# A change to a kernel

A Trainium2 kernel in Tile. Each change is traced through the code before it is run; then its result is given, and at the end why.

## The inputs

From the reference program:

~~~python
kernel_name = 'mk_sandwich_d1_jaxref_r8_37dac5'
~~~

The reference program's inputs, by name, type and shape:

~~~text
L0_attn_x: float32 [2, 1024, 128]
L0_attn_gamma_in: float32 [128]
L0_attn_Wq: float32 [128, 1024]
L0_attn_Wk: float32 [128, 1024]
L0_attn_Wv: float32 [128, 1024]
L0_attn_gnn_w: float32 [2, 64, 64]
L0_attn_gnn_b: float32 [2, 64]
L0_attn_lin_w: float32 [64, 64]
L0_attn_lin_b: float32 [64]
L0_attn_Wo: float32 [1024, 128]
L0_attn_gamma_out: float32 [128]
L0_ffn_wqkv: float32 [2, 128, 1536]
L0_ffn_q_scale: float32 [2, 64]
L0_ffn_k_scale: float32 [2, 64]
L0_ffn_wo: float32 [2, 512, 128]
L0_ffn_ln_g: float32 [2, 128]
L0_ffn_ln_b: float32 [2, 128]
L0_ffn_w1: float32 [2, 128, 682]
L0_ffn_b1: float32 [2, 682]
L0_ffn_w2: float32 [2, 341, 128]
L0_ffn_b2: float32 [2, 128]
~~~

## The kernel

This version passes the check below. Parts that the changes do not touch are left out, as marked.

~~~python
from contextlib import ExitStack
import concourse.bass as bass
import concourse.tile as tile
from concourse import mybir
from concourse.masks import make_identity
# ... lines 6 to 11 stand in the diff
PSUM = bass.MemoryType.PSUM
P = 128
B, N, DIM = 2, 1024, 128
NB = N // P
H1, D = 16, 64
NPAIR = H1 // 2
DEPTH, H2 = 2, 8
INNER = H2 * D
HID = 341
WINDOW = 64
CH = 4
NC_ = NB // CH
TC = CH * P
EPS = 1e-5
NEG = -1e30
HCH = [(0, 128), (128, 128), (256, HID - 256)]
@with_exitstack
def sandwich(
    ctx: ExitStack,
# ... lines 31 to 55 left out
):
    nc = tc.nc
    V, S, G, T = nc.vector, nc.scalar, nc.gpsimd, nc.tensor
    const = ctx.enter_context(tc.tile_pool(name="const", bufs=1))
    small = ctx.enter_context(tc.tile_pool(name="small", bufs=3))
    psS = ctx.enter_context(tc.tile_pool(name="psS", bufs=2, space=PSUM))
    psT = ctx.enter_context(tc.tile_pool(name="psT", bufs=2, space=PSUM))
    psM = ctx.enter_context(tc.tile_pool(name="psM", bufs=2, space=PSUM))
    flip = [0]
    def evac(o, i):
        flip[0] ^= 1
        if flip[0]:
            S.copy(o, i)
        else:
            V.tensor_copy(o, i)
    def bank(pool, name, shape):
        return pool.tile(shape, F32, tag="b", name=name)
    def col(ap):
        return ap.rearrange("(p o) -> p o", o=1)
    def f32(ap):
# ... lines 76 to 83 stand in the diff
    xl = const.tile([P, N], F32R, name="xl")
    x1 = [
# ... lines 86 to 110 stand in the diff
        wp = c1.enter_context(tc.tile_pool(name="wp", bufs=1))
        p1 = c1.enter_context(tc.tile_pool(name="p1", bufs=1))
        p2 = c1.enter_context(tc.tile_pool(name="p2", bufs=2))
        wj = c1.enter_context(tc.tile_pool(name="wj", bufs=1))
        p3 = c1.enter_context(tc.tile_pool(name="p3", bufs=3))
        g_in = wp.tile([P, 1], F32, name="g_in")
        nc.sync.dma_start(g_in, col(gamma_in))
        def weights(name, src, c0, n, k, bufs):
            st = wj.tile([P, n], F32, name=name + "s", bufs=bufs)
            hi = wj.tile([P, n], F32R, name=name + "h", bufs=bufs)
            lo = wj.tile([P, n], F32R, name=name + "l", bufs=bufs)
            nc.sync.dma_start(st, src[:, c0 : c0 + n])
            S.activation(hi, st, AF.Copy, scale=k)
            V.scalar_tensor_tensor(lo, st, k, f32(hi), ALU.mult, ALU.subtract)
            return hi, lo
        def block_diag(name, src):
            t = wp.tile([P, P], F32, name=name)
            G.memset(t, 0.0)
            for e in range(2):
                nc.scalar.dma_start(t[e * D : (e + 1) * D, e * D : (e + 1) * D], src)
# ... lines 131 to 134 left out
        lb = wp.tile([P, 1], F32, name="lb")
# ... lines 136 to 140 left out
        g_out = wp.tile([P, DIM], F32, name="g_out")
        nc.scalar.dma_start(g_out, gamma_out.partition_broadcast(P))
        wo2 = wp.tile([P, NPAIR, DIM], F32, name="wo2_")
        y0 = wp.tile([P, 1], F32, name="y0")
        def out_weights():
            pt = bank(psT, "pt", [P, 4, P])
            T.transpose(pt[:, 0, :], lw, ident)
            lwT = wp.tile([P, P], F32, name="lwT")
            V.tensor_copy(lwT, pt[:, 0, :])
            for g in range(2):
                pw = bank(psM, "pm", [P, 4, P])
                T.matmul(
                    pw.rearrange("p a b -> p (a b)"),
                    lwT,
                    wo_sb[:, g * 4 : g * 4 + 4, :].rearrange("p a b -> p (a b)"),
                    start=True,
                    stop=True,
                )
                V.tensor_copy(wo2[:, g * 4 : g * 4 + 4, :], pw)
            pw = bank(psM, "pm", [P, 512])
            for h in range(NPAIR):
                T.matmul(
                    pw[:, 0:1], wo_sb[:, h, :], lb, start=h == 0, stop=h == NPAIR - 1
# ... lines 164 to 211 stand in the diff
            return 8 * jb + ib if jb < 4 else (7 - jb) * 9 + ib + 1
        count = [0]
        vcur = [None]
        def project(b, hp):
            r = Pair()
            r.b, r.hp = b, hp
            r.Q, r.K1, r.K2 = (
                [p3.tile([P, N], F32R, name=f"{nm_}{e}", tag=nm_) for e in range(2)]
                for nm_ in ("Q", "Kh", "Kl")
            )
            r.LT = [p2.tile([P, 36, P], F32, name=f"LT{e}") for e in range(2)]
            r.Z = p2.tile([P, NB, 2], F32, name="Z")
            r.A = p2.tile([P, NB, 2], F32, name="A")
            def qk(wi, c, hi, lo):
                own = [slice(e * D, (e + 1) * D) for e in range(2)]
                s = slice(c * 512, (c + 1) * 512)
                ps = bank(psM, "pm", [P, 512])
                T.matmul(ps, hi, xh[:, s], start=True, stop=False)
                T.matmul(ps, hi, xl[:, s], start=False, stop=False)
                T.matmul(ps, lo, xh[:, s], start=False, stop=True)
                for e in range(2):
                    o, t = own[e], own[1 - e]
                    if wi == 0:
                        S.copy(r.Q[e][o, s], ps[o, :])
                        V.tensor_tensor(
                            r.Q[e][t, s], ps[o, :], f32(r.Q[e][o, s]), ALU.subtract
                        )
                    else:
                        S.copy(r.K1[e][o, s], ps[o, :])
                        V.tensor_tensor(
                            r.K2[e][o, s], ps[o, :], f32(r.K1[e][o, s]), ALU.subtract
                        )
# ... lines 244 to 251 stand in the diff
                r.V = vcur[0][:, :, (hp % 2) * P : (hp % 2 + 1) * P]
                if hp % 2 == 0:
                    for g in range(NB // 2):
                        pv = bank(psM, "pm", [P, 2, 2 * P])
                        for i in range(2):
                            rows = slice((g * 2 + i) * P, (g * 2 + i + 1) * P)
                            o = pv[:, i, :]
                            T.matmul(o, xh[:, rows], hi, start=True, stop=False)
                            T.matmul(o, xh[:, rows], lo, start=False, stop=False)
                            T.matmul(o, xl[:, rows], hi, start=False, stop=True)
                        evac(vv[:, g * 2 : g * 2 + 2, :], pv)
                        yield
                else:
                    for g in range(NB // 2):
                        yield
                for c in range(2):
                    qk(1, c, *wk_)
                    yield
                    qk(0, c, *wq_)
                    yield
            return r, steps()
        def scores(r, e, ib):
            w = (ib + 1) * P
            ps = bank(psS, "ps_s", [P, 2, 512])
            for c in range((w + 511) // 512):
                n = min(512, w - c * 512)
                s = slice(c * 512, c * 512 + n)
                lhs = r.Q[e][:, ib * P : w]
                T.matmul(ps[:, c, :n], lhs, r.K2[e][:, s], start=True, stop=False)
                T.matmul(ps[:, c, :n], lhs, r.K1[e][:, s], start=False, stop=True)
            flat = ps.rearrange("p a b -> p (a b)")
            dg = flat[:, ib * P : w]
            V.tensor_tensor(dg, dg, masks_sb[:, 2, :], ALU.add)
            nm = small.tile([P, 1], F32, name="nm")
# ... lines 286 to 292 stand in the diff
        def flip_blocks(r, e, ib, ex):
            w = (ib + 1) * P
            junk = p1.tile([P, P], F32, name="junk")
            V.scalar_tensor_tensor(
                junk,
                ex[:, ib * P : w],
                1.0,
                ident,
                ALU.mult,
                ALU.mult,
                accum_out=r.A[:, ib, e : e + 1],
            )
            for j0 in range(0, ib + 1, 4):
# ... lines 306 to 309 left out
                pt = bank(psT, "pt", [P, 4, P])
                for i, j in enumerate(js):
                    T.transpose(pt[:, i, :], ex[:, j * P : (j + 1) * P], ident)
                p0 = pos(js[0], ib)
                st = 8 if j0 == 0 else 9
                evac(r.LT[e][:, p0 : p0 + st * (n - 1) + 1 : st, :], pt[:, :n, :])
        def spread(r, c, F, pv, j0, j1):
            for jb in range(j0, j1):
# ... lines 318 to 320 left out
                for e in range(2):
                    hd = slice(e * D, (e + 1) * D)
                    q0 = pos(jb, i0)
# ... lines 324 to 333 left out
        def graph(r, l, aggT, F, dst, c):
# ... lines 335 to 341 left out
            pg = bank(psM, "pm", [P, 4, P])
# ... lines 343 to 351 left out
        def self_loops(r, c):
            for e in range(2):
                p0, st = (0, 9) if c == 0 else (8, 8)
# ... lines 355 to 364 left out
        def layers(r, before):
# ... lines 366 to 369 left out
            V.reciprocal(r.rdeg, r.rdeg)
            r.oT = []
            r.f1 = p1.tile([P, NB, P], F32, name="f1")
            f0 = p1.tile([P, NB, P], F32, name="f0")
            def attended(c, pv):
                b4 = slice(4 * c, 4 * c + 4)
                oT = p3.tile([P, 512], F32, name="oT")
                r.oT.append(oT)
                evac(oT, pv)
                cv = p2.tile([P, 4, P], F32, name="cv", bufs=1)
                G.tensor_tensor(
                    eh(cv),
                    eh(r.V[:, b4]),
                    oma[:, b4].unsqueeze(3).to_broadcast([P, 4, 2, D]),
                    ALU.mult,
                )
                self_loops(r, c)
                pt = bank(psT, "pt", [P, 4, P])
                for i in range(4):
                    T.transpose(pt[:, i, :], cv[:, i, :], ident)
                aggT = p2.tile([P, 512], F32, name="aggT")
# ... lines 391 to 397 stand in the diff
            yield 0.45
            if before:
                b_graph, b_rest = before
                yield from b_graph()
            graph(r, 0, aggT, r.V, f0, 0)
            gelu(f0, 0)
            yield 0.48
            pv = bank(psM, "pm", [P, 512])
            yield from spread(r, 1, r.V, pv, 0, 3)
            if before:
                yield from b_rest()
            yield from spread(r, 1, r.V, pv, 3, 8)
            aggT = attended(1, pv)
            yield 0.45
            pv = bank(psM, "pm", [P, 512])
            yield from spread(r, 0, f0, pv, 0, 2)
            graph(r, 0, aggT, r.V, f0, 1)
            gelu(f0, 1)
            yield 0.48
            yield from spread(r, 0, f0, pv, 2, 4)
            aggT = p2.tile([P, 512], F32, name="aggT")
            evac(aggT, pv)
            pv = bank(psM, "pm", [P, 512])
            yield from spread(r, 1, f0, pv, 0, 2)
            graph(r, 1, aggT, f0, r.f1, 0)
            yield 0.48
            yield from spread(r, 1, f0, pv, 2, 8)
            aggT = p2.tile([P, 512], F32, name="aggT")
            evac(aggT, pv)
            def last_graph():
# ... lines 428 to 430 left out
                yield 0.48
            def rest():
                for c in range(2):
                    s = slice(c * 512, (c + 1) * 512)
                    pt = bank(psT, "pt", [P, 4, P])
                    for i in range(4):
                        T.transpose(pt[:, i, :], r.f1[:, 4 * c + i, :], ident)
                    fT = p2.tile([P, 512], F32, name="fT")
                    evac(fT, pt.rearrange("p a b -> p (a b)"))
                    yield 0.45
# ... lines 441 to 447 stand in the diff
                        V.tensor_tensor(y, py, y, ALU.add)
# ... lines 449 to 455 stand in the diff
        out_weights()
        order = [(b, hp) for b in range(B) for hp in range(NPAIR)]
        blk_order = [(e, ib) for e in range(2) for ib in (0, 7, 1, 6, 2, 5, 3, 4)]
        pend, last = None, None
        DELAY = 1
        for k, (b, hp) in enumerate(order):
            r = nxt
# ... lines 463 to 477 stand in the diff
                    while done < WORK * spent / 20.6:
                        w = next(pend, None)
                        if w is None:
                            break
                        done += w
            while waiting:
                flip_blocks(*waiting.pop(0))
            if todo:
                for _ in todo:
                    pass
            if pend:
                for _ in pend:
# ... lines 490 to 758 stand in the diff
    "L0_attn_gamma_out", "L0_ffn_wqkv", "L0_ffn_q_scale", "L0_ffn_k_scale", "L0_ffn_wo",
    "L0_ffn_ln_g", "L0_ffn_ln_b", "L0_ffn_w1", "L0_ffn_b1", "L0_ffn_w2", "L0_ffn_b2",
]
_OUTS = [((B, N, DIM), "float32")]
def _constants():
    import numpy as np
    f = np.float32
    i = np.arange(P)[:, None]
    j = np.arange(P)[None, :]
    q = i % WINDOW
    band = (j >= q) & (j <= q + WINDOW)
    first = band & ((i >= WINDOW) | (j >= WINDOW))
    masks = np.stack([np.where(ok, 0.0, NEG) for ok in (band, first, j <= i)], axis=1)
    half = np.arange(0, D, 2, dtype=f)
    inv = f(1.0) / f(10000.0) ** (half / f(D))
    t = np.arange(N, dtype=f)
    fr = (t[:, None] * inv[None, :]).astype(f).astype(np.float64)
    base = (half + f(0.4 * D)) / f(1.4 * D)
    power = (t - N // 2) / f(WINDOW // 2)
    scale = base[None, :].astype(np.float64) ** power[:, None].astype(np.float64)
# ... lines 779 to 781 left out
    rot = np.stack(
# ... lines 783 to 790 left out
    rot = rot.reshape(NB, P, 4, D).transpose(1, 0, 2, 3)
    return np.ascontiguousarray(masks, dtype=f), np.ascontiguousarray(rot, dtype=f)
def kernel(**inputs):
# ... lines 794 to 799 left out
    masks, rot = _constants()
    arrays, args = {}, []
    for name, a in [(n, inputs[n]) for n in _INS] + [("masks", masks), ("rot", rot)]:
        a = _np.ascontiguousarray(a)
        arrays[f"in_{name}_dram"] = a
        args.append(nc.dram_tensor(f"in_{name}_dram", a.shape, _mybir.dt.from_np(a.dtype), kind="ExternalInput").ap())
    for i, (shape, dtype) in enumerate(_OUTS):
        dt = _mybir.dt.from_np(_np.dtype(dtype))
        args.append(nc.dram_tensor(f"out_{i}_dram", shape, dt, kind="ExternalOutput").ap())
# ... lines 809 to 813 left out
~~~

## The check

Each version is built for the chip and then run in the instruction-level simulator with its race detector on. The run must end, and the outputs must be finite and agree with the reference within bounds. A version can fail by a data race, a semaphore race, a deadlock, NaN or inf, wrong values, a read of memory that it has not written, or a refusal by the build. The simulator fills memory that was never written with NaN and refuses most reads of bytes that still belong to an earlier tile. Tile gives a tile its slot at its first write; tiles of one tag take their slots in the order in which the code first writes them, while other ready work may be reordered; a deadlock over slots is found when the kernel is built.

## Change 1, to the kernel above

~~~diff
--- before.py
+++ after.py
@@ -6,6 +6,7 @@
 from concourse._compat import with_exitstack
 F32 = mybir.dt.float32
 F32R = mybir.dt.float32r
+I32 = mybir.dt.int32
 AF = mybir.ActivationFunctionType
 ALU = mybir.AluOpType
 AX = mybir.AxisListType
@@ -76,8 +77,6 @@
         return ap.bitcast(F32)
     ident = const.tile([P, P], F32, name="ident")
     make_identity(nc, ident)
-    eps = const.tile([P, 1], F32, name="eps")
-    V.memset(eps, EPS)
     masks_sb = const.tile([P, 3, P], F32, name="masks_sb")
     nc.sync.dma_start(masks_sb, masks)
     xh = const.tile([P, N], F32R, name="xh")
@@ -86,25 +85,48 @@
         const.tile([P, NB, DIM], F32, name="x1"),
         f32(xh).rearrange("p (t c) -> p t c", t=NB),
     ]
-    yT = [const.tile([P, N], F32, name=f"y{b}") for b in range(B)]
-    xc = [[yT[b][:, c * TC : (c + 1) * TC] for c in range(NC_)] for b in range(B)]
-    def ln_stats(srcs):
+    X = [const.tile([P, NC_, TC + 2], F32, name=f"X{b}") for b in range(B)]
+    lower, upper = slice(0, D), slice(D, P)
+    last_table = [None]
+    def act(*a, **k):
+        i = S.activation(*a, **k).ins
+        if last_table[0] is not None:
+            tc.add_manual_dep(
+                i,
+                last_table[0].name,
+                mybir.DependencyInfo(
+                    mybir.DependencyClass.NoSync, mybir.DependencyReason.DATA
+                ),
+                reason="table order",
+            )
+        last_table[0] = i
+    def rsqrt(y, x, tmp):
+        V.tensor_scalar(tmp.bitcast(I32), x.bitcast(I32), 1, None, ALU.logical_shift_right)
+        V.tensor_scalar(
+            y.bitcast(I32), tmp.bitcast(I32), -1.0, float(0x5F3759DF), ALU.mult, ALU.add
+        )
+        for _ in range(3):
+            V.tensor_tensor(tmp, y, y, ALU.mult)
+            V.scalar_tensor_tensor(tmp, tmp, -0.5, x, ALU.mult, ALU.mult)
+            V.scalar_tensor_tensor(y, tmp, 1.5, y, ALU.add, ALU.mult)
+    def ln_stats(srcs, twice=False):
         n = len(srcs)
         st = small.tile([P, NB, 6], F32, name="st")
         mv = small.tile([P, NB, 2], F32, name="mv")
         for i, s in enumerate(srcs):
             V.bn_stats(st[:, i, :], s)
             V.bn_aggr(mv[:, i, :], st[:, i, :])
-        rs = small.tile([P, NB], F32, name="rs")
-        S.activation(rs[:, :n], mv[:, :n, 1], AF.Sqrt, bias=eps)
-        V.reciprocal(rs[:, :n], rs[:, :n])
-        return mv, rs
-    def ln(dsts, srcs):
-        mv, rs = ln_stats(srcs)
+        va = small.tile([P, 3, NB], F32, name="va")
+        k, e = (1.0 + EPS, EPS * EPS) if twice else (1.0, EPS)
+        V.tensor_scalar(va[:, 0, :n], mv[:, :n, 1], k, e, ALU.mult, ALU.add)
+        rsqrt(va[:, 1, :n], va[:, 0, :n], va[:, 2, :n])
+        return mv, va[:, 1]
+    def scaled(dst, src, mv, rs, i):
+        V.tensor_scalar(dst, src, mv[:, i, 0:1], rs[:, i : i + 1], ALU.subtract, ALU.mult)
+    def ln(dsts, srcs, twice=False):
+        mv, rs = ln_stats(srcs, twice)
         for i, (d, s) in enumerate(zip(dsts, srcs)):
-            V.tensor_scalar(
-                d, s, mv[:, i, 0:1], rs[:, i : i + 1], ALU.subtract, ALU.mult
-            )
+            scaled(d, s, mv, rs, i)
     def blocks(t):
         return [t[:, i, :] for i in range(t.shape[1])]
     with ExitStack() as c1:
@@ -164,48 +186,58 @@
                 )
             V.tensor_copy(y0, pw[:, 0:1])
         def head(b):
-            t = p3.tile([P, NB, DIM], F32, name="lnx", tag="ex")
-            for i in range(2):
-                s = slice(i * 4, i * 4 + 4)
+            for g in range(NB // 4):
+                t = p3.tile([P, NB, DIM], F32, name="lnx", tag="ex")[:, :4, :]
                 nc.sync.dma_start(
-                    t[:, s, :], x[b, i * 512 : i * 512 + 512].rearrange("(t p) c -> p t c", p=P)
-                )
-            ln(blocks(t), blocks(t))
-            ln(blocks(t), blocks(t))
-            for g in range(NB // 4):
+                    t, x[b, g * 512 : g * 512 + 512].rearrange("(t p) c -> p t c", p=P)
+                )
+                mv, rs = ln_stats(blocks(t), twice=True)
+                yield
+                for i in range(4):
+                    scaled(t[:, i, :], t[:, i, :], mv, rs, i)
                 s = slice(g * 512, (g + 1) * 512)
                 pt = bank(psT, "pt", [P, 4, P])
                 for i in range(4):
-                    T.transpose(pt[:, i, :], t[:, g * 4 + i, :], ident)
+                    T.transpose(pt[:, i, :], t[:, i, :], ident)
                 flat = pt.rearrange("p a b -> p (a b)")
                 S.activation(xh[:, s], flat, AF.Copy, scale=g_in)
                 V.scalar_tensor_tensor(
                     xl[:, s], flat, g_in, f32(xh[:, s]), ALU.mult, ALU.subtract
                 )
+                yield
         def tail(b):
-            y = p3.tile([P, NB, DIM], F32, name="yb", tag="ex")
             for g in range(NB // 4):
+                y = p3.tile([P, NB, DIM], F32, name="yb", tag="ex")
+                t, y = y[:, 4:, :], y[:, :4, :]
+                rows = slice(g * 512, g * 512 + 512)
+                nc.sync.dma_start(t, x[b, rows].rearrange("(t p) c -> p t c", p=P))
                 pt = bank(psT, "pt", [P, 4, P])
                 for i in range(4):
-                    r = slice((g * 4 + i) * P, (g * 4 + i + 1) * P)
-                    T.transpose(pt[:, i, :], yT[b][:, r], ident)
-                S.copy(y[:, g * 4 : g * 4 + 4, :], pt)
-            ln(blocks(y), blocks(y))
-            G.tensor_tensor(
-                y, y, g_out.unsqueeze(1).to_broadcast([P, NB, DIM]), ALU.mult
-            )
-            ln(blocks(y), blocks(y))
-            t = p3.tile([P, NB, DIM], F32, name="xb", tag="ex")
-            nc.sync.dma_start(t, x[b].rearrange("(t p) c -> p t c", p=P))
-            G.tensor_tensor(y, t, y, ALU.add)
-            nc.sync.dma_start(x1[b], y)
-            t = p3.tile([P, NB, DIM], F32, name="lnx1", tag="ex")
-            ln(blocks(t), blocks(y))
-            for c in range(NC_):
+                    T.transpose(pt[:, i, :], X[b][:, g, i * P : (i + 1) * P], ident)
+                mv, rs = ln_stats(blocks(pt))
+                for i in range(4):
+                    scaled(y[:, i, :], pt[:, i, :], mv, rs, i)
+                yield
+                G.tensor_tensor(
+                    y, y, g_out.unsqueeze(1).to_broadcast([P, 4, DIM]), ALU.mult
+                )
+                ln(blocks(y), blocks(y))
+                yield
+                G.tensor_tensor(y, t, y, ALU.add)
+                nc.sync.dma_start(x1[b][:, g * 4 : g * 4 + 4, :], y)
+                ln(blocks(t), blocks(y))
+                yield
                 pt = bank(psT, "pt", [P, CH, P])
                 for i in range(CH):
-                    T.transpose(pt[:, i, :], t[:, c * CH + i, :], ident)
-                evac(xc[b][c], pt.rearrange("p a b -> p (a b)"))
+                    T.transpose(pt[:, i, :], t[:, i, :], ident)
+                flat = pt.rearrange("p a b -> p (a b)")
+                S.copy(X[b][lower, g, 0:TC], flat[lower, :])
+                V.tensor_copy(X[b][upper, g, 1 : TC + 1], flat[upper, :])
+                if g == 0:
+                    G.memset(X[b][upper, 0, 0:1], 0.0)
+                else:
+                    V.tensor_copy(X[b][upper, g, 0:1], X[b][upper, g - 1, TC : TC + 1])
+                yield
         class Pair:
             pass
         def pos(jb, ib):
@@ -244,8 +276,8 @@
                         nc.sync.dma_start(f32(r.K1[e][t, s]), f32(r.K1[e][o, s]))
                         nc.sync.dma_start(f32(r.K2[e][t, s]), f32(r.K2[e][o, s]))
             def steps():
-                wq_ = weights("q", Wq, hp * P, P, D**-0.5, 2)
-                wk_ = weights("k", Wk, hp * P, P, 1.0, 2)
+                wq_ = weights("q", Wq, hp * P, P, D**-0.5, 1)
+                wk_ = weights("k", Wk, hp * P, P, 1.0, 1)
                 if hp % 2 == 0:
                     hi, lo = weights("v", Wv, hp * P, 2 * P, 1.0, 1)
                     vv = vcur[0] = p2.tile([P, NB, 2 * P], F32, name="vv")
@@ -286,7 +318,7 @@
             V.tensor_reduce(nm, flat[:, :w], AX.X, ALU.max, negate=True)
             ex = p3.tile([P, N], F32, name="ex", tag="ex")
             z = r.Z[:, ib, e : e + 1]
-            S.activation(ex[:, :w], flat[:, :w], AF.Exp, bias=nm, accum_out=z)
+            act(ex[:, :w], flat[:, :w], AF.Exp, bias=nm, accum_out=z)
             V.reciprocal(z, z)
             G.tensor_scalar(ex[:, :w], ex[:, :w], z, 1.0, ALU.mult, ALU.mult)
             return ex
@@ -391,7 +423,7 @@
                 V.tensor_tensor(aggT, pt.rearrange("p a b -> p (a b)"), oT, ALU.add)
                 return aggT
             def gelu(t, c):
-                S.activation(t[:, 4 * c : 4 * c + 4], t[:, 4 * c : 4 * c + 4], AF.Gelu)
+                act(t[:, 4 * c : 4 * c + 4], t[:, 4 * c : 4 * c + 4], AF.Gelu)
             pv = bank(psM, "pm", [P, 512])
             yield from spread(r, 0, r.V, pv, 0, 4)
             aggT = attended(0, pv)
@@ -441,7 +473,7 @@
                     py = bank(psM, "pm", [P, 512])
                     T.matmul(py, wo_sb[:, r.hp, :], r.oT[c], start=True, stop=False)
                     T.matmul(py, wo2[:, r.hp, :], fT, start=False, stop=True)
-                    y = yT[r.b][:, s]
+                    y = X[r.b][:, c, 0:TC]
                     if r.hp == 0:
                         S.activation(y, py, AF.Identity, bias=y0)
                     else:
@@ -449,7 +481,8 @@
                     yield 1.7
             r.left = (last_graph, rest)
         WORK = 15.4 + 0.9 + 2 + 4.3
-        head(0)
+        for _ in head(0):
+            pass
         nxt, todo = project(0, 0)
         for _ in todo:
             pass
@@ -463,15 +496,20 @@
             done = spent = 0.0
             waiting = []
             todo = None
+            side = None
             if k + 1 < len(order):
-                if hp == NPAIR - 1 and b + 1 < B:
-                    head(b + 1)
                 nxt, todo = project(*order[k + 1])
+                if hp == NPAIR - 1:
+                    side = head(b + 1)
+            if b == 1 and hp == 2:
+                side = tail(0)
             for i, (e, ib) in enumerate(blk_order):
                 waiting.append((r, e, ib, scores(r, e, ib)))
                 if len(waiting) > DELAY:
                     flip_blocks(*waiting.pop(0))
-                if todo and (i in (1, 3, 5, 7) or i in (9, 11, 13, 15)):
+                if side and i % 2 == 0:
+                    next(side, None)
+                if todo and i % 2 and (i > 8 or hp < NPAIR - 1):
                     next(todo, None)
                 spent += 0.3 + 0.22 * (ib + 1)
                 if pend:
@@ -490,269 +528,327 @@
                     pass
             pend = layers(r, last.left if last else None)
             last = r
-            if b == 1 and hp == 1:
-                tail(0)
         for _ in pend:
             pass
         for g in last.left:
             for _ in g():
                 pass
-        tail(1)
+        for _ in tail(1):
+            pass
     wp = ctx.enter_context(tc.tile_pool(name="wp2", bufs=1))
     p1 = ctx.enter_context(tc.tile_pool(name="q1", bufs=1))
     p2 = ctx.enter_context(tc.tile_pool(name="q2", bufs=2))
-    wqkv_sb = [wp.tile([P, 3 * INNER], F32, name=f"wqkv{l}") for l in range(DEPTH)]
-    for l in range(DEPTH):
-        nc.sync.dma_start(wqkv_sb[l], wqkv[l])
-    wo2_sb, w1_sb, w2_sb, lg_sb, lb_sb, b1_sb, b2_sb = ([] for _ in range(7))
-    rot_sb = wp.tile([P, NB, 4, D], F32, name="rot_sb")
-    nc.scalar.dma_start(rot_sb, rot)
-    qs_sb = []
-    for l in range(DEPTH):
-        t = wp.tile([P, 2, D], F32, name=f"qs{l}")
-        nc.scalar.dma_start(t[:, 0, :], q_scale[l].partition_broadcast(P))
-        nc.scalar.dma_start(t[:, 1, :], k_scale[l].partition_broadcast(P))
-        qs_sb.append(t)
-        t = wp.tile([P, INNER // P, DIM], F32, name=f"wo{l}")
-        nc.sync.dma_start(t, wo[l].rearrange("(h p) c -> p h c", p=P))
-        wo2_sb.append(t)
-        t = wp.tile([P, 2 * HID], F32, name=f"w1{l}")
-        nc.sync.dma_start(t, w1[l])
-        w1_sb.append(t)
-        t = wp.tile([P, 3, DIM], F32, name=f"w2{l}")
-        for c, (o, m) in enumerate(HCH):
-            nc.sync.dma_start(t[:m, c, :], w2[l, o : o + m, :])
-        w2_sb.append(t)
-        t = wp.tile([P, 6], F32, name=f"b1{l}")
+    p5 = ctx.enter_context(tc.tile_pool(name="q5", bufs=5))
+    class Layer:
+        pass
+    def load_layer(l):
+        w = Layer()
+        st = p1.tile([P, 3 * INNER], F32, name="wst", tag="m")
+        nc.sync.dma_start(st, wqkv[l])
+        w.tab = p1.tile([P, NB, 2, 2, D], F32, name="tab")
+        nc.scalar.dma_start(w.tab.rearrange("p t a w d -> p t (a w) d"), rot)
+        w.qkv = [wp.tile([P, 3 * INNER], F32R, name=f"wqkv{i}{l}") for i in range(2)]
+        for c in range(3):
+            s = slice(c * INNER, (c + 1) * INNER)
+            S.copy(w.qkv[0][:, s], st[:, s])
+            V.tensor_tensor(w.qkv[1][:, s], st[:, s], f32(w.qkv[0][:, s]), ALU.subtract)
+        qs = p1.tile([P, 2, D], F32, name="qs")
+        nc.scalar.dma_start(qs[:, 0, :], q_scale[l].partition_broadcast(P))
+        nc.scalar.dma_start(qs[:, 1, :], k_scale[l].partition_broadcast(P))
+        h = D // 2
+        for a, o, n in ((0, 0, D), (1, h, h)):
+            for p in range(0, D, n):
+                t = w.tab[:, :, a, :, p : p + n]
+                sc = qs[:, :, (p + o) % D : (p + o) % D + n]
+                G.tensor_tensor(t, t, sc.unsqueeze(1).to_broadcast([P, NB, 2, n]), ALU.mult)
+        w.wo = wp.tile([P, INNER // P, DIM], F32, name=f"wo{l}")
+        nc.sync.dma_start(w.wo, wo[l].rearrange("(h p) c -> p h c", p=P))
+        st1 = p1.tile([P, 2, 3, P], F32, name="w1st", tag="m")
+        G.memset(st1[:, :, 2, HID - 2 * P :], 0.0)
+        nc.sync.dma_start(
+            st1.rearrange("p a b c -> p a (b c)")[:, :, 0:HID],
+            w1[l].rearrange("p (a c) -> p a c", a=2),
+        )
+        lg = small.tile([P, 1], F32, name="lg")
+        lb = small.tile([P, 1], F32, name="lb")
+        nc.scalar.dma_start(lg, col(ln_g[l]))
+        nc.scalar.dma_start(lb, col(ln_b[l]))
+        w.w1 = [wp.tile([P, 2, 3, P], F32R, name=f"w1{i}{l}") for i in range(2)]
+        S.activation(w.w1[0], st1, AF.Copy, scale=lg)
+        V.scalar_tensor_tensor(w.w1[1], st1, lg, f32(w.w1[0]), ALU.mult, ALU.subtract)
+        w.b1 = wp.tile([P, 2, 3], F32, name=f"b1{l}")
+        G.memset(w.b1, 0.0)
         for g in range(2):
             for c, (o, m) in enumerate(HCH):
                 nc.scalar.dma_start(
-                    t[:m, g * 3 + c : g * 3 + c + 1],
-                    col(b1[l, g * HID + o : g * HID + o + m]),
-                )
-        b1_sb.append(t)
-        for lst, src, nm_ in ((lg_sb, ln_g, "lg"), (lb_sb, ln_b, "lb"), (b2_sb, b2, "b2")):
-            t = wp.tile([P, 1], F32, name=f"{nm_}{l}")
-            nc.scalar.dma_start(t, col(src[l]))
-            lst.append(t)
-    def rot_tables(l):
-        t = p1.tile([P, NB, 2, 2, D], F32, name="tab")
-        r4 = rot_sb.rearrange("p t (a w) d -> p t a w d", a=2)
-        qs = qs_sb[l].unsqueeze(1)
-        h = D // 2
-        G.tensor_tensor(
-            t[:, :, 0], r4[:, :, 0], qs.to_broadcast([P, NB, 2, D]), ALU.mult
-        )
-        for a, o in ((0, h), (h, 0)):
-            G.tensor_tensor(
-                t[:, :, 1, :, a : a + h],
-                r4[:, :, 1, :, a : a + h],
-                qs[:, :, :, o : o + h].to_broadcast([P, NB, 2, h]),
+                    w.b1[:m, g, c : c + 1], col(b1[l, g * HID + o : g * HID + o + m])
+                )
+        pb = bank(psM, "pm", [P, 512])
+        for g in range(2):
+            for c in range(3):
+                i = g * 3 + c
+                T.matmul(pb[:, i : i + 1], st1[:, g, c, :], lb, start=True, stop=True)
+        bf = w.b1.rearrange("p a b -> p (a b)")
+        V.tensor_tensor(bf, pb[:, 0:6], bf, ALU.add)
+        w.w2 = wp.tile([P, 3, DIM], F32, name=f"w2{l}")
+        G.memset(w.w2[:, 2, :], 0.0)
+        for c, (o, m) in enumerate(HCH):
+            nc.sync.dma_start(w.w2[:m, c, :], w2[l, o : o + m, :])
+        w.b2 = wp.tile([P, 1], F32, name=f"b2{l}")
+        nc.scalar.dma_start(w.b2, col(b2[l]))
+        return w
+    class Job:
+        pass
+    hd2 = D // 2
+    def begin_a(j):
+        j.hh = p2.tile([P, TC], F32R, name="hh")
+        j.hl = p2.tile([P, TC], F32R, name="hl")
+        S.copy(j.hh, j.X[:, 0:TC])
+        V.tensor_tensor(j.hl, j.X[:, 0:TC], f32(j.hh), ALU.subtract)
+        j.KT = p2.tile([P, 4, WINDOW + TC], F32, name="KT")
+        if j.c == 0:
+            G.memset(j.KT[:, :, 0:WINDOW], 0.0)
+        else:
+            G.tensor_copy(j.KT[:, :, 0:WINDOW], j.prev.KT[:, :, TC : TC + WINDOW])
+        j.v, j.vo, j.QT, j.raw, j.ss = [], [], [], [], []
+    def project2(j, t):
+        w, c = j.w, j.c
+        cols = slice(t * P, (t + 1) * P)
+        ps = bank(psS, "ps_qk", [P, 2, 512])
+        pv = bank(psM, "pm", [P, INNER])
+        for i, o in enumerate((ps[:, 0, :], ps[:, 1, :], pv)):
+            s = slice(i * INNER, (i + 1) * INNER)
+            T.matmul(o, j.hh[:, cols], w.qkv[0][:, s], start=True, stop=False)
+            T.matmul(o, j.hh[:, cols], w.qkv[1][:, s], start=False, stop=False)
+            T.matmul(o, j.hl[:, cols], w.qkv[0][:, s], start=False, stop=True)
+        raw = p5.tile([P, 2, H2, D], F32, name="raw", bufs=4)
+        j.raw.append(raw)
+        flat = ps.rearrange("p a b -> p (a b)")
+        S.copy(raw.rearrange("p w h d -> p (w h d)"), flat)
+        sq = p2.tile([P, 2 * H2, D], F32, name="sq", tag="t4")
+        S.activation(sq.rearrange("p h d -> p (h d)"), flat, AF.Square)
+        if t % 2 == 0:
+            j.ss.append(small.tile([P, 3, 2, 2 * H2], F32, name="ss", bufs=4))
+        ss = j.ss[t // 2]
+        V.tensor_reduce(ss[:, 0, t % 2], sq, AX.X, ALU.add)
+        v = p5.tile([P, INNER], F32, name="v", bufs=6)
+        vo = p5.tile([P, INNER], F32, name="vo", bufs=6)
+        evac(v, pv)
+        if t == 0 and c == 0:
+            G.memset(vo[:D, :], 0.0)
+        else:
+            before = j.v[-1] if t else j.prev.v[-1]
+            nc.sync.dma_start(vo[:D, :], before[D:P, :])
+        nc.sync.dma_start(vo[D:P, :], v[:D, :])
+        j.v.append(v)
+        j.vo.append(vo)
+        tb = c * CH + t
+        qb = p2.tile([P, 2, H2, D], F32, name="qb", tag="t4")
+        for a, o in ((0, hd2), (hd2, 0)):
+            V.tensor_tensor(
+                qb[:, :, :, a : a + hd2],
+                raw[:, :, :, o : o + hd2],
+                w.tab[:, tb, 1, :, a : a + hd2].unsqueeze(2).to_broadcast([P, 2, H2, hd2]),
                 ALU.mult,
             )
-        return t
-    def shifted(name, cur, prev):
-        t = p2.tile([P, TC], F32, name=name)
-        u = slice(D, P)
-        G.tensor_copy(t[:D, :], cur[:D, :])
-        G.tensor_copy(t[u, 1:TC], cur[u, 0 : TC - 1])
-        if prev is None:
-            G.memset(t[u, 0:1], 0.0)
-        else:
-            G.tensor_copy(t[u, 0:1], prev[u, TC - 1 : TC])
-        return t
-    def chunk(l, b, c, tab, st):
-        cur, prev = xc[b][c], xc[b][c - 1] if c else None
-        hA = shifted("hA", cur, prev)
-        w = wqkv_sb[l]
-        raw = p1.tile([P, CH, 2 * H2, D], F32, name="raw")
-        v = p2.tile([P, CH, INNER], F32, name="v")
-        vo = p1.tile([P, CH, INNER], F32, name="vo")
-        ss = small.tile([P, CH, 2 * H2], F32, name="ss")
-        if c == 0:
-            G.memset(vo[:D, 0, :], 0.0)
-        else:
-            nc.sync.dma_start(vo[:D, 0, :], st["v"][D:P, CH - 1, :])
-        for t in range(CH):
-            lhs = hA[:, t * P : (t + 1) * P]
-            ps = bank(psS, "ps_qk", [P, 2, 512])
-            for i in range(2):
-                T.matmul(
-                    ps[:, i, :], lhs, w[:, i * INNER : (i + 1) * INNER], start=True, stop=True
-                )
-            pv = bank(psM, "pm", [P, INNER])
-            T.matmul(pv, lhs, w[:, 2 * INNER :], start=True, stop=True)
-            S.copy(
-                raw[:, t].rearrange("p h d -> p (h d)"), ps.rearrange("p a b -> p (a b)")
+        G.tensor_tensor(
+            raw, raw, w.tab[:, tb, 0].unsqueeze(2).to_broadcast([P, 2, H2, D]), ALU.mult
+        )
+        G.tensor_tensor(raw, raw, qb, ALU.add)
+        if t % 2:
+            x, y, tmp = (ss[:, i].rearrange("p t h -> p (t h)") for i in range(3))
+            V.tensor_scalar_max(x, x, 1e-24)
+            rsqrt(y, x, tmp)
+    def rn(j, t, i):
+        return j.ss[t // 2][:, 1, t % 2, i * H2 : (i + 1) * H2]
+    def turn(j, t):
+        raw = j.raw[t]
+        G.tensor_tensor(
+            raw[:, 1], raw[:, 1], rn(j, t, 1).unsqueeze(2).to_broadcast([P, H2, D]), ALU.mult
+        )
+        QT = p5.tile([P, 4, P], F32, name="QT", bufs=3)
+        j.QT.append(QT)
+        k0 = WINDOW + t * P
+        for i, dst in ((0, QT), (1, j.KT[:, :, k0 : k0 + P])):
+            pt = bank(psT, "pt", [P, 4, P])
+            for hp in range(4):
+                T.transpose(
+                    pt[:, hp, :],
+                    raw[:, i, 2 * hp : 2 * hp + 2, :].rearrange("p h d -> p (h d)"),
+                    ident,
+                )
+            evac(dst, pt)
+    def attend(j, t):
+        mask = masks_sb[:, 1 if j.c == 0 and t == 0 else 0, :]
+        ps = bank(psS, "ps_l", [P, 2, 4, P])
+        for hp in range(4):
+            for e in range(2):
+                rows = slice(e * D, (e + 1) * D)
+                for wn in range(2):
+                    q0 = wn * WINDOW
+                    k0 = t * P + q0
+                    T.matmul(
+                        ps[wn * D : (wn + 1) * D, e, hp, :],
+                        j.QT[t][rows, hp, q0 : q0 + WINDOW],
+                        j.KT[rows, hp, k0 : k0 + 2 * WINDOW],
+                        start=True,
+                        stop=True,
+                    )
+        sm = p2.tile([P, 8, P], F32, name="sm")
+        V.tensor_tensor(
+            sm,
+            ps.rearrange("p e h k -> p (e h) k"),
+            mask.unsqueeze(1).to_broadcast([P, 8, P]),
+            ALU.add,
+        )
+        rq = small.tile([P, 2, 4], F32, name="rq8")
+        V.tensor_copy(rq, rn(j, t, 0).rearrange("p (h e) -> p e h", e=2))
+        rq = rq.rearrange("p e h -> p (e h)")
+        nm = small.tile([P, 8], F32, name="nm8")
+        V.tensor_reduce(nm, sm, AX.X, ALU.max, negate=True)
+        V.tensor_tensor(nm, nm, rq, ALU.mult)
+        z = small.tile([P, 8], F32, name="z8")
+        for i in range(8):
+            act(
+                sm[:, i, :],
+                sm[:, i, :],
+                AF.Exp,
+                bias=nm[:, i : i + 1],
+                scale=rq[:, i : i + 1],
+                accum_out=z[:, i : i + 1],
             )
-            evac(v[:, t, :], pv)
-            nc.sync.dma_start(vo[D:P, t, :], v[:D, t, :])
-            if t + 1 < CH:
-                nc.sync.dma_start(vo[:D, t + 1, :], v[D:P, t, :])
-            sq = p2.tile([P, 2 * H2, D], F32, name="sq", tag="t4")
-            G.tensor_tensor(sq, raw[:, t], raw[:, t], ALU.mult)
-            V.tensor_reduce(ss[:, t, :], sq, AX.X, ALU.add)
-        ssf = ss.rearrange("p t h -> p (t h)")
-        V.tensor_scalar_max(ssf, ssf, 1e-24)
-        S.activation(ssf, ssf, AF.Sqrt)
-        V.reciprocal(ssf, ssf)
-        QT = p1.tile([P, 4, TC], F32, name="QT2")
-        KT = p2.tile([P, 4, WINDOW + TC], F32, name="KT2")
-        if c == 0:
-            G.memset(KT[:, :, 0:WINDOW], 0.0)
-        else:
-            G.tensor_copy(KT[:, :, 0:WINDOW], st["KT"][:, :, TC : TC + WINDOW])
-        h = D // 2
-        for t in range(CH):
-            tb = c * CH + t
-            n = raw[:, t]
-            V.tensor_tensor(
-                n, n, ss[:, t, :].unsqueeze(2).to_broadcast([P, 2 * H2, D]), ALU.mult
-            )
-            n4 = n.rearrange("p (w h) d -> p w h d", w=2)
-            qa = p2.tile([P, 2, H2, D], F32, name="qa", tag="t4")
-            qb = p1.tile([P, 2, H2, D], F32, name="qb")
-            G.tensor_tensor(
-                qa, n4, tab[:, tb, 0].unsqueeze(2).to_broadcast([P, 2, H2, D]), ALU.mult
-            )
-            for a, o in ((0, h), (h, 0)):
-                V.tensor_tensor(
-                    qb[:, :, :, a : a + h],
-                    n4[:, :, :, o : o + h],
-                    tab[:, tb, 1, :, a : a + h]
-                    .unsqueeze(2)
-                    .to_broadcast([P, 2, H2, h]),
-                    ALU.mult,
-                )
-            V.tensor_tensor(qa, qa, qb, ALU.add)
-            for i, dst in ((0, QT[:, :, t * P : (t + 1) * P]),
-                           (1, KT[:, :, WINDOW + t * P : WINDOW + (t + 1) * P])):
-                pt = bank(psT, "pt", [P, 4, P])
-                for hp in range(4):
-                    T.transpose(
-                        pt[:, hp, :],
-                        qa[:, i, 2 * hp : 2 * hp + 2, :].rearrange("p h d -> p (h d)"),
-                        ident,
-                    )
-                evac(dst, pt)
-        OT = p1.tile([P, 4, TC], F32, name="OT")
-        for t in range(CH):
-            mask = masks_sb[:, 1 if c == 0 and t == 0 else 0, :]
-            ps = bank(psS, "ps_l", [P, 2, 4, P])
-            for hp in range(4):
-                for e in range(2):
-                    rows = slice(e * D, (e + 1) * D)
-                    for wn in range(2):
-                        q0 = t * P + wn * WINDOW
-                        T.matmul(
-                            ps[wn * D : (wn + 1) * D, e, hp, :],
-                            QT[rows, hp, q0 : q0 + WINDOW],
-                            KT[rows, hp, q0 : q0 + 2 * WINDOW],
-                            start=True,
-                            stop=True,
-                        )
-            sm = p2.tile([P, 8, P], F32, name="sm")
-            V.tensor_tensor(
-                sm,
-                ps.rearrange("p e h k -> p (e h) k"),
-                mask.unsqueeze(1).to_broadcast([P, 8, P]),
-                ALU.add,
-            )
-            nm = small.tile([P, 8], F32, name="nm8")
-            V.tensor_reduce(nm, sm, AX.X, ALU.max, negate=True)
-            z = small.tile([P, 8], F32, name="z8")
-            for i in range(8):
-                S.activation(
-                    sm[:, i, :],
-                    sm[:, i, :],
-                    AF.Exp,
-                    bias=nm[:, i : i + 1],
-                    accum_out=z[:, i : i + 1],
-                )
-            V.reciprocal(z, z)
-            G.tensor_tensor(
-                sm, sm, z.unsqueeze(2).to_broadcast([P, 8, P]), ALU.mult
-            )
-            pT = p2.tile([P, 8, P], F32, name="pT")
-            for g in range(2):
-                pt = bank(psT, "pt", [P, 4, P])
-                for i in range(4):
-                    T.transpose(pt[:, i, :], sm[:, g * 4 + i, :], ident)
-                evac(pT[:, g * 4 : g * 4 + 4, :], pt)
-            po = bank(psM, "pm", [P, 4, P])
-            for hp in range(4):
+        V.reciprocal(z, z)
+        G.tensor_tensor(sm, sm, z.unsqueeze(2).to_broadcast([P, 8, P]), ALU.mult)
+        return sm
+    def attended2(j, t, sm):
+        if t == 0:
+            j.OT = p1.tile([P, 4, TC], F32, name="OT")
+        pT = []
+        for g in range(2):
+            pt = bank(psT, "pt", [P, 4, P])
+            for i in range(4):
+                T.transpose(pt[:, i, :], sm[:, g * 4 + i, :], ident)
+            pT.append(p2.tile([P, 4, P], F32, name="pT", bufs=3))
+            evac(pT[g], pt)
+        po = bank(psM, "pm", [P, 4, P])
+        for hp in range(4):
+            for wn in range(2):
+                q = slice(wn * WINDOW, (wn + 1) * WINDOW)
                 for e in range(2):
                     hd = slice((2 * hp + e) * D, (2 * hp + e + 1) * D)
-                    for wn in range(2):
-                        q = slice(wn * WINDOW, (wn + 1) * WINDOW)
-                        T.matmul(
-                            po[e * D : (e + 1) * D, hp, q],
-                            (v if wn else vo)[:, t, hd],
-                            pT[:, e * 4 + hp, q],
-                            start=True,
-                            stop=True,
-                        )
-            evac(OT[:, :, t * P : (t + 1) * P], po)
+                    T.matmul(
+                        po[e * D : (e + 1) * D, hp, q],
+                        (j.v if wn else j.vo)[t][:, hd],
+                        pT[e][:, hp, q],
+                        start=True,
+                        stop=True,
+                    )
+        evac(j.OT[:, :, t * P : (t + 1) * P], po)
+    def stage_c(j):
+        w = j.w
         px = bank(psM, "pm", [P, TC])
         for hp in range(4):
-            T.matmul(px, wo2_sb[l][:, hp, :], OT[:, hp, :], start=hp == 0, stop=hp == 3)
-        xa = p2.tile([P, TC], F32, name="xa", bufs=3)
-        V.tensor_tensor(xa, px, cur, ALU.add)
-        hB = shifted("hB", xa, st["xa"] if c else None)
+            T.matmul(px, w.wo[:, hp, :], j.OT[:, hp, :], start=hp == 0, stop=hp == 3)
+        halves = ((lower, slice(0, TC)), (upper, slice(1, TC + 1)))
+        xa = j.xa = p2.tile([P, TC + 2], F32, name="xa")
+        for rows, s in halves:
+            V.tensor_tensor(xa[rows, s], px[rows, :], j.X[rows, s], ALU.add)
+        def first(t, prev):
+            if prev is None:
+                G.memset(t[upper, 0:1], 0.0)
+            else:
+                V.tensor_copy(t[upper, 0:1], prev[upper, TC : TC + 1])
+        first(xa, j.prev.xa if j.c else None)
         pt = bank(psT, "pt", [P, CH, P])
         for i in range(CH):
-            T.transpose(pt[:, i, :], hB[:, i * P : (i + 1) * P], ident)
-        hn = p1.tile([P, CH, P], F32, name="hn", tag="hn")
+            T.transpose(pt[:, i, :], xa[:, i * P : (i + 1) * P], ident)
+        hn = p1.tile([P, CH, P], F32, name="hn")
         ln(blocks(hn), [pt[:, i, :] for i in range(CH)])
+        yield
         pt = bank(psT, "pt", [P, CH, P])
         for i in range(CH):
             T.transpose(pt[:, i, :], hn[:, i, :], ident)
-        hT = p2.tile([P, TC], F32, name="hT")
-        S.activation(
-            hT,
-            pt.rearrange("p a b -> p (a b)"),
-            AF.Identity,
-            bias=lb_sb[l],
-            scale=lg_sb[l],
-        )
+        hT = [p1.tile([P, TC], F32R, name=f"hT{i}") for i in range(2)]
+        flat = pt.rearrange("p a b -> p (a b)")
+        S.copy(hT[0], flat)
+        V.tensor_tensor(hT[1], flat, f32(hT[0]), ALU.subtract)
+        yield
         m = p1.tile([P, 3, TC], F32, name="m")
-        for i, (o, k) in enumerate(HCH):
+        for i in range(3):
             pa = bank(psM, "pm", [P, TC])
             pg = bank(psM, "pm", [P, TC])
-            T.matmul(pg[:k, :], w1_sb[l][:, HID + o : HID + o + k], hT, start=True, stop=True)
-            T.matmul(pa[:k, :], w1_sb[l][:, o : o + k], hT, start=True, stop=True)
-            ge = p2.tile([P, TC], F32, name="ge")
-            S.activation(ge[:k, :], pg[:k, :], AF.Gelu, bias=b1_sb[l][:k, 3 + i : 4 + i])
+            for g, o in ((1, pg), (0, pa)):
+                T.matmul(o, w.w1[0][:, g, i, :], hT[0], start=True, stop=False)
+                T.matmul(o, w.w1[0][:, g, i, :], hT[1], start=False, stop=False)
+                T.matmul(o, w.w1[1][:, g, i, :], hT[0], start=False, stop=True)
+            ge = p2.tile([P, TC], F32, name="ge", bufs=1)
+            act(ge, pg, AF.Gelu, bias=w.b1[:, 1, i : i + 1])
             V.scalar_tensor_tensor(
-                m[:k, i, :], pa[:k, :], b1_sb[l][:k, i : i + 1], ge[:k, :], ALU.add, ALU.mult
+                m[:, i, :], pa, w.b1[:, 0, i : i + 1], ge, ALU.add, ALU.mult
             )
+        yield
         px = bank(psM, "pm", [P, TC])
-        for i, (o, k) in enumerate(HCH):
-            T.matmul(px, w2_sb[l][:k, i, :], m[:k, i, :], start=i == 0, stop=i == 2)
-        nx = p2.tile([P, TC], F32, name="nx", bufs=5)
-        V.scalar_tensor_tensor(nx, px, b2_sb[l], xa, ALU.add, ALU.add)
-        st.update(v=v, KT=KT, xa=xa)
-        return nx
-    def finish(b, c, src):
-        pt = bank(psT, "pt", [P, CH, P])
-        for i in range(CH):
-            T.transpose(pt[:, i, :], src[:, i * P : (i + 1) * P], ident)
-        o = p1.tile([P, CH, P], F32, name="o", tag="hn")
-        ln(blocks(o), [pt[:, i, :] for i in range(CH)])
-        G.tensor_tensor(o, o, x1[b][:, c * CH : (c + 1) * CH, :], ALU.add)
-        nc.sync.dma_start(
-            out[b, c * TC : (c + 1) * TC, :].rearrange("(t p) d -> p t d", p=P), o
-        )
+        for i in range(3):
+            T.matmul(px, w.w2[:, i, :], m[:, i, :], start=i == 0, stop=i == 2)
+        if j.l < DEPTH - 1:
+            nx = j.nx = p5.tile([P, TC + 2], F32, name="nx")
+            for rows, s in halves:
+                V.scalar_tensor_tensor(
+                    nx[rows, s], px[rows, :], w.b2[rows, :], xa[rows, s], ALU.add, ALU.add
+                )
+            first(nx, j.prev.nx if j.c else None)
+        else:
+            nx = p5.tile([P, TC], F32, name="nx")
+            for rows, s in halves:
+                V.scalar_tensor_tensor(
+                    nx[rows, :], px[rows, :], w.b2[rows, :], xa[rows, s], ALU.add, ALU.add
+                )
+            pt = bank(psT, "pt", [P, CH, P])
+            for i in range(CH):
+                T.transpose(pt[:, i, :], nx[:, i * P : (i + 1) * P], ident)
+            o = p1.tile([P, CH, P], F32, name="o", tag="hn")
+            ln(blocks(o), [pt[:, i, :] for i in range(CH)])
+            G.tensor_tensor(o, o, x1[j.b][:, j.c * CH : (j.c + 1) * CH, :], ALU.add)
+            nc.sync.dma_start(
+                out[j.b, j.c * TC : (j.c + 1) * TC, :].rearrange("(t p) d -> p t d", p=P), o
+            )
+        yield
+    jobs = []
     for l in range(DEPTH):
-        tab = rot_tables(l)
-        new = [[None] * NC_ for _ in range(B)]
         for b in range(B):
-            st = {}
             for c in range(NC_):
-                new[b][c] = chunk(l, b, c, tab, st)
-                if l == DEPTH - 1:
-                    finish(b, c, new[b][c])
-        xc = new
+                j = Job()
+                j.l, j.b, j.c = l, b, c
+                j.prev = jobs[-1] if c else None
+                jobs.append(j)
+    tiles = [(j, t) for j in jobs for t in range(CH)]
+    n = len(tiles)
+    soft = {}
+    ends = {}
+    def at(s):
+        return tiles[s] if 0 <= s < n else None
+    for s in range(n + 12):
+        if s >= 8 and (s - 8) // CH < len(jobs):
+            i = (s - 8) // CH
+            if s % CH == 0:
+                ends[i] = stage_c(jobs[i])
+            next(ends[i])
+        if at(s - 4):
+            attended2(*at(s - 4), soft.pop(s - 4))
+        if at(s - 3):
+            soft[s - 3] = attend(*at(s - 3))
+        if at(s - 2):
+            turn(*at(s - 2))
+        if at(s):
+            j, t = at(s)
+            if t == 0:
+                k = jobs.index(j)
+                if j.b == 0 and j.c == 0:
+                    w = load_layer(j.l)
+                j.w = w
+                j.X = X[j.b][:, j.c, :] if j.l == 0 else jobs[k - B * NC_].nx
+                begin_a(j)
+            project2(j, t)
 _INS = [
     "L0_attn_x", "L0_attn_gamma_in", "L0_attn_Wq", "L0_attn_Wk", "L0_attn_Wv",
     "L0_attn_gnn_w", "L0_attn_gnn_b", "L0_attn_lin_w", "L0_attn_lin_b", "L0_attn_Wo",
~~~

### Trace

1. The hunks in order:
 - `I32` is added. The `eps` tile goes. `yT` becomes `X[b]`, [P, 2, 514].
 - `act` chains activations by a NoSync edge. `rsqrt` is added, and `ln_stats`/`scaled` use tag `va`.
 - `head` and `tail` become generators holding tag "ex" tiles (3 slots) over yields.
 - Weights "q"/"k" go from 2 buffers to 1. Exp and Gelu go through `act`. `y` moves to `X[r.b][:, c, 0:TC]`.
 - The main loop drives `side` on even `i`.
 - Phase two is rewritten as a pipeline over 32 tiles: `load_layer`, `begin_a`, `project2`, `turn`, `attend`, `attended2`, `stage_c`; pools wp2, q1, q2, q5; PSUM pools psS, psT, psM.

2. `rsqrt`: is the integer seed sound? The shift runs on raw bits. The multiply-add is fp32, since the Trainium skill (VectorE page) says integers are converted and exact only below 2^24. The seed is therefore off by tens of units, and three Newton trips absorb that. `tmp = y*y`, then `*-0.5*x`, then `(tmp+1.5)*y` is the right recurrence. Every tmp, x and y slice is written before it is read.

3. `twice`: the first norm leaves variance v/(v+e). The product of both scales is 1/sqrt(v + e·v + e²), which is what `(1.0 + EPS, EPS * EPS)` gives. Closed.

4. `head(b+1)` at hp 7: does projection read `xh` too early? Yields are 2 per g, so four calls at i = 0, 2, 4, 6 finish all writes. `todo` advances only for i = 9, 11, 13, 15. Project's own Q and K tiles are first written inside the steps. Ordered.

5. `tail(0)` at k=10: is X[0] complete? Pair 7's `left` runs inside pair 8's `layers`, which is pended at the end of k=8 and drained in k=9. Complete. Eight yields meet eight even values of i.

6. Tag "ex" while tail holds `y`: the live tiles are y, ex of i-1 and ex of i, so three in three slots. At i=2 the flip of ex0 has already been issued at i=1. `y` is last read at i=6 and the next one starts at i=8. Slots come from a free pool, so nothing here needs a fourth.

7. "q"/"k" with one buffer: a pair's steps are drained before the next pair's steps begin, so the old reads precede the new writes. The `act` edges follow program order, so they add no cycle as long as that order can run.

8. X layout: lower rows use columns 0..511 and upper rows 1..512. Column 0 of the upper rows comes from memset for g=0 and from `X[b][upper, g - 1, TC : TC + 1]` for g=1. `begin_a` reads 0:TC and `stage_c` reads the halves; both are written. Column 513 is never read.

9. Phase two space, in bytes per partition, rounded to 32:
 - const: 512+1536+3·4096+2·4128 = 22592.
 - small: 9 tags, 544·3 = 1632, plus ss 384·4 = 1536, so 3168.
 - wp2: 24576+4096+12288+3072+128 = 44160.
 - q1: 6144+8192+512+8192+2048+4096 = 29184.
 - q2: 8192+18432+8192+8192+4160+6144+2048 = 55360.
 - q5: 16384+12288+12288+6144+10400 = 57504.
 The sum is 211968, against about 212,800. It fits by about 800 on the printed lines; small tiles in left-out lines could take part of that.

10. Pipeline order within step s: `stage_c`, `attended2(s-4)`, `attend(s-3)`, `turn(s-2)`, then `begin_a`/`project2(s)`. Buffer depths: raw is live for s-2..s in 4 slots, and v/vo for s-4..s in 6. `OT` of job 0 is read by `stage_c` at s=8 before tile 4 writes the new one at s=8. nx of job k-4 is ready at s=4k-5, before its use at 4k. These hold.

11. KT: who writes the bytes that `begin_a` carries over? For c=1 the line is `G.tensor_copy(j.KT[:, :, 0:WINDOW], j.prev.KT[:, :, TC : TC + WINDOW])`, reading prev columns 512..575. The KT writers are the memset of 0:64 for c=0, this copy, and `turn`, whose destination is `j.KT[:, :, k0 : k0 + P]` with `k0 = WINDOW + t * P`. For t=0 that is 64..191, t=1 192..319, t=2 320..447, t=3 448..575. Only t=3 supplies 512..575.

12. Run by hand:
 - s=0: begin_a(job 0), with memset of 0..63.
 - s=2: turn(tile 0). s=3: turn(tile 1).
 - s=4: turn(tile 2) writes 320..447, then tile 4 has t=0 and c=1, so begin_a(job 1) issues the copy from job 0's KT columns 512..575.
 - s=5: turn(tile 3) writes 448..575 for the first time.
 The read is traced before its only writer. Tile derives dependencies from the traced accesses, so the later write becomes a write-after-read behind the copy, and nothing can put the data in first.

13. Is this repeated or patched? `attend` for job 1, t=0 at s=7 reads KT columns 0..127 for its first window, including the carried 0..63. No other line rewrites 0..63. A middle boundary (job 3, s=12) and the last (job 7, s=28) show the same off-by-one: the turn of tile 4k-1 comes at s=4k+1 while the copy is at 4k. On those later trips job 2's or 6's slot holds an older tile's columns. The old code made the copy after the previous chunk's whole turn loop, so its data existed.

14. Remaining places, briefly. `w1st` pad columns 341..383 are memset before the DMA of 0:341. b1 and w2 pads are memset. w2's third slice has zero rows beyond 85, and m is fully written. `prev.v[-1]` at t=0 is tile s-1, already written. `prev.xa` at c=1 was written four steps before.

15. Weighing: the earliest certain fault is job 1's carry-over copy, which reads 64 columns in each of four KT rows per partition that their tile never wrote. It occurs on every schedule, ahead of any softmax result. The simulator would object to the read itself; were it let through, NaN or stale keys would follow. The thin space margin is the smaller, uncertain risk. The forecast is a refused read of unwritten or foreign bytes.

Verdict before the run: it reads memory that it has not written, or goes out of bounds (chance of passing: 3 in 100).

### Result

The version read memory that it had not written, or went out of bounds.

~~~text
RuntimeError: Attempt to read data for sbuf tensor KT_9854 (id: 1440) accessed memory that's potentially conflicting with
  - LT1_8360 (line 254, id: 1242)
~~~

## Trying a fix

Steps 11 to 13 found this: the refused read of KT_9854, over bytes left by LT1_8360, matches the carry-over copy in `begin_a`, one step before its source is written. The copy belongs in `turn` at t=0, one step after that writer and before its first use in `attend`.

~~~diff
--- before.py
+++ after.py
@@ -609,6 +609,4 @@
         if j.c == 0:
             G.memset(j.KT[:, :, 0:WINDOW], 0.0)
-        else:
-            G.tensor_copy(j.KT[:, :, 0:WINDOW], j.prev.KT[:, :, TC : TC + WINDOW])
         j.v, j.vo, j.QT, j.raw, j.ss = [], [], [], [], []
     def project2(j, t):
@@ -663,4 +661,6 @@
         return j.ss[t // 2][:, 1, t % 2, i * H2 : (i + 1) * H2]
     def turn(j, t):
+        if t == 0 and j.c:
+            G.tensor_copy(j.KT[:, :, 0:WINDOW], j.prev.KT[:, :, TC : TC + WINDOW])
         raw = j.raw[t]
         G.tensor_tensor(
~~~

For job k with c=1 the copy is now traced at s=4k+2, after the turn of tile 4k-1 at s=4k+1 and before `attend` at s=4k+3. First writes of KT keep job order, and two slots suffice: job 0's last read is at s=6, job 2's memset at s=8. No space is added. The remaining risk is a second fault later in phase two that the refused read hid. Chance of passing: 86 in 100.

The patched version passed the check.

The run confirms that the copy in `turn` meets written columns and that no second fault was hidden behind the refused read; the patched version was not run on a chip. The patch cures the fault. It gives up only issuing the carry two steps earlier, where its source did not yet exist. `attend` at t=0, before its matmuls, could hold the copy as well.

## Why change 1 failed

What decides the case is program order: Tile derives each dependency from the accesses as traced, so a read traced before its only writer makes that writer wait and never receives its data. Before the change `chunk` finished its turn loop before the next chunk copied from `st["KT"]`. A chip would be harmed too (not run), since the first window of job 1 would use stale bytes as keys, and nothing rewrites columns 0..63.

The trace in hindsight. One phrase was false: step 15 puts the read ahead of any softmax result, but `attend` for tile 0 is issued at s=3 and for tile 1 at s=4, both before job 1's `begin_a`. The forecast does not rest on it. Steps 11 and 12 decided the case, and step 13's boundaries recount correctly, with copies at s=12 and s=28 and turns at s=13 and s=29.

Step 9 left a space doubt, which leaned on left-out lines for small tiles. Its total recounts to 211968 of about 212,800 bytes, and the first result settles the doubt, because the build finished and a simulator read failed. The patched version keeps the same tiles and shows no space fault. Its pass also leaves the closures of steps 2 to 8 unchallenged in the simulator.

To carry over. When a chunked loop becomes a staggered pipeline, list for each carry between chunks the step that writes its last columns and the step that issues the carry. A carry left in the early stage can be traced before its writer, and Tile then keeps that wrong order.
